# A change to a kernel

A Trainium2 kernel in raw Bass. Each change is traced through the code before it is run; then its result is given, and at the end why.

## The inputs

From the reference program:

~~~python
kernel_name = 'mk_xattn_ffn_d2_seqx_r4_c7b9ee'
~~~

The reference program's inputs, by name, type and shape:

~~~text
x: float32 [8, 256, 512]
ctx_2048: float32 [8, 256, 512]
L0_xattn_ssm_kernel: float32 [32, 512]
L0_xattn_D: float32 [32]
L0_ffn_router_w: float32 [512, 16]
L0_ffn_router_b: float32 [16]
L0_ffn_expert_w: float32 [512, 512]
L0_ffn_expert_b: float32 [512]
L1_xattn_Wh: float32 [4, 128, 128]
L1_xattn_wg_w: float32 [512, 512]
L1_xattn_wo_w: float32 [512, 512]
L1_xattn_gn_gamma: float32 [512]
L1_xattn_gn_beta: float32 [512]
L1_ffn_Wg: float32 [1408, 512]
L1_ffn_Wu: float32 [1408, 512]
L1_ffn_Wd: float32 [512, 1408]
L1_ffn_Wr: float32 [8, 512]
L1_ffn_Ag: float32 [8, 16, 512]
L1_ffn_Bg: float32 [8, 1408, 16]
L1_ffn_Au: float32 [8, 16, 512]
L1_ffn_Bu: float32 [8, 1408, 16]
L1_ffn_Ad: float32 [8, 16, 1408]
L1_ffn_Bd: float32 [8, 512, 16]
~~~

## The kernel

This version passes the check below. Parts that the changes do not touch are left out, as marked.

~~~python
from contextlib import ExitStack
import concourse.bass as bass
from concourse import mybir
F32 = mybir.dt.float32
F32R = mybir.dt.float32r
I32 = mybir.dt.int32
ALU = mybir.AluOpType
ACT = mybir.ActivationFunctionType
X_AXIS = mybir.AxisListType.X
P = 128
BATCH, SEQ, DIM = 8, 256, 512
TOKENS = BATCH * SEQ
TILES = TOKENS // P
KB = DIM // P
GROUP = 4
GROUPS = TILES // GROUP
GTOK = GROUP * P
EPS = 1e-5
GN_EPS = 1e-3
HEADS, HD = 32, 8
# ... lines 21 to 23 left out
EXPERTS = 16
CAPACITY = TOKENS // EXPERTS
BITS = 30
STEPS = BITS // 2
BIT_STEPS = 4
RHEADS = DIM // P
FE, RANK = 8, 16
DFF = 1408
CHUNKS = DFF // P
# ... lines 33 to 36 left out
def build(nc, x, ctx_in, taps, d_heads, consts, bits, rw, rb, ew, eb, wh, decay, wg, wo, gb,
# ... lines 38 to 48 left out
    with stack:
        start_of, primed = {}, []
        def sem(name, start=0):
            s = stack.enter_context(nc.semaphore(name))
            if start:
                start_of[s.name] = start
                primed.append((s, start))
            return s
        def sems(name, n, start=0):
            return [sem(f"{name}{i}", start) for i in range(n)]
        banks = stack.enter_context(nc.psum_tensor("banks", [P, 8, 512], F32))
        BASE = 16512
        CT_AT = BASE + 43008
        QT_AT, XH_AT, XL_AT, W_AT = (CT_AT + i * 32768 for i in (1, 2, 3, 4))
        def place(spot, *buffers):
            made = []
            for name, shape, dt in buffers:
                t = nc.alloc_sbuf_tensor_at(name, shape, dt, offset=spot)
                n = 4
                for s in shape[1:]:
                    n *= s
                spot += -(-n // 32) * 32
                made.append(t)
            assert spot <= BASE + 212832
            return made
        xres, cst, mhalf, stat6, mom, vare, rstd, nmr, gate = place(
# ... lines 75 to 77 left out
        xn, = place(BASE + 34816, ("xn", [P, GROUP, DIM], F32))
# ... lines 79 to 94 left out
        lg, st_, junk, eqs, scan, onesr, lsc, cnt, pre, met, over, vs = place(
            W_AT + 17408, ("lg", [P, TILES * EXPERTS], F32), ("st_", [P, 2 * P], F32), ("junk", [P, 3, 2 * P], F32),
            ("eqs", [P, 2 * P], F32), ("scan", [P, 2 * P], F32), ("onesr", [P, P], F32), ("lsc", [P, 2 * TILES], F32),
            ("cnt", [P, 8], F32), ("pre", [P, 8], I32), ("met", [P, 4], F32), ("over", [P, 1], F32),
            ("vs", [P, 16], F32))
# ... lines 100 to 103 left out
        ye, = place(XH_AT, ("ye", [P, KB * TOKENS], F32))
        xt, = place(XL_AT, ("xt", [P, KB * TOKENS], F32))
        ret, = place(XH_AT, ("ret", [P, TILES, DIM], F32))
        vh, vl, cch, ccl, whh, whl, grh, grl = place(
            QT_AT, ("vh", [P, TILES, P], F32R), ("vl", [P, TILES, P], F32R), ("cch", [P, 2, GTOK], F32R),
            ("ccl", [P, 2, GTOK], F32R), ("whh", [P, RHEADS, P], F32R), ("whl", [P, RHEADS, P], F32R),
            ("grh", [P, RHEADS, P], F32R), ("grl", [P, RHEADS, P], F32R))
        wht, = place(QT_AT, ("wht", [P, RHEADS, P], F32))
        mth, mtl, aw, ah, al, dmask, xxh, xxl = place(
# ... lines 113 to 125 stand in the diff
        lwf, = place(W_AT + 32256, ("lwf", [P, LW], F32))
        lwl, = place(W_AT + 32256, ("lwl", [P, LW], F32R))
        frc, = place(W_AT, ("frc", [P, KB, 2 * FE], F32R))
        ra0, = place(LW_AT + 4 * KB * FE, ("ra0", [P, 2, GTOK], F32))
        ra1, = place(W_AT + 32256 + 4 * KB * FE, ("ra1", [P, 2, GTOK], F32))
        xf, = place(XH_AT, ("xf", [P, GROUPS, 2, KB, GTOK], F32R))
        rhl, = place(XH_AT, ("rhl", [P, 2, 2, 4, GTOK], F32R))
        wst, guh, dnh, hf, silu, zf, zh, zl = place(
            CT_AT, ("wst", [P, 2, GU_W + DN_W], F32), ("guh", [P, 2, GU_W], F32R), ("dnh", [P, 2, DN_W], F32R),
# ... lines 135 to 141 left out
        rs2, rs1 = place(W_AT + 9216, ("rs2", [P, 2, GTOK], F32), ("rs1", [P, 2, GTOK], F32))
        spr, = place(CT_AT + 64512, ("spr", [2 * FE, 2 * P], F32))
        hot2, = place(W_AT + 1024 + 4096, ("hot2", [2 * FE, GTOK], F32))
        rs0, = place(W_AT + 19456, ("rs0", [P, 2, GTOK], F32))
        rt, rsm, rt8 = place(BASE + 34816, ("rt", [P, 6, TILES * FE], F32), ("rsm", [P, 5, TILES], F32),
                             ("rt8", [P, TILES * 4 * FE], F32))
        mk, = place(BASE + 34816, ("mk", [P, 4, GTOK], F32))
        r_made = (rs0, rs1, rs2, ra0)
# ... lines 150 to 155 stand in the diff
            return ap.rearrange("p (k n) -> p k n", k=KB)
        def turned_group(t, g):
            return t[:, :].rearrange("p (k n) -> p k n", k=KB)[:, :, bass.ts(g, GTOK)]
# ... lines 159 to 161 left out
            n = t.shape[2]
            return bass.AP(t[:, :, :].tensor, u * n + offset, [[t.shape[1] * n, P]] + dims)
# ... lines 164 to 170 stand in the diff
        kern_in, kern_ready, toep_written = sem("kern_in"), sem("kern_ready"), sem("toep_written")
        strip_in = sems("strip_in", 3)
# ... lines 173 to 176 left out
        o_turned, x_summed, pair_stats, pair_var, pair_pow, pair_rstd = (
            sem(n) for n in ("o_turned", "x_summed", "pair_stats", "pair_var", "pair_pow", "pair_rstd"))
        xn_ready, xn_turned, xth_ready, xtl_ready = (sem(n) for n in ("xn_ready", "xn_turned", "xth_ready", "xtl_ready"))
# ... lines 180 to 187 left out
        grh_ready, grl_ready, cch_ready, ccl_ready, xxh_ready, xxl_ready = (
            sem(n) for n in ("grh_ready", "grl_ready", "cch_ready", "ccl_ready", "xxh_ready", "xxl_ready"))
        m_done = sem("m_done")
        mv_done, sc_done = sems("mv_done", 2, 1), sems("sc_done", 2, 1)
        mth_ready, vh_ready = sem("mth_ready"), sem("vh_ready")
        mtl_ready, vl_ready = sems("mtl_ready", 2, 1), sems("vl_ready", 2, 1)
# ... lines 194 to 203 stand in the diff
            sem(n) for n in ("xfh_ready", "xfl_ready", "lf_out", "lf_copied", "lf_tok"))
        ra_done, ra_copied, r_vec, r_exp = (sem(n) for n in ("ra_done", "ra_copied", "r_vec", "r_exp"))
# ... lines 206 to 215 left out
        def raised(s):
            return start_of.get(s.name, 0)
        def hold(eng, s, value):
            eng.wait_ge(s, raised(s) + value)
            eng.sem_inc(passed, 1)
        def ln_stats(dve, st, g, src, ready, eps, wait=True):
            s = ln[st]
            dve.wait_ge(s["xn"], raised(s["xn"]) + GROUP * g)
            dve.sem_inc(passed, 1)
            for j in range(GROUP):
                ready(j)
                i = dve.bn_stats(stat6[:, j, :], src(j))
            i.then_inc(s["stats"], 1)
            dve.wait_ge(s["stats"], 2 * g + 1)
            dve.sem_inc(passed, 1)
            for j in range(GROUP):
                i = dve.bn_aggr(mom[:, j, :], stat6[:, j, :])
            i.then_inc(s["stats"], 1)
            dve.wait_ge(s["stats"], 2 * g + 2)
            dve.tensor_scalar(vare[:, 0, :], mom[:, :, 1], eps, None, ALU.add).then_inc(s["var"], 1)
            if wait:
                dve.wait_ge(s["rstd"], g + 1)
        def ln_apply(dve, st, j, src):
            dve.tensor_scalar(xn[:, j, :], src, mom[:, j, 0:1], rstd[:, j:j + 1],
                              ALU.subtract, ALU.mult).then_inc(ln[st]["xn"], 1)
# ... lines 241 to 243 left out
                pool.tensor_tensor(rstd[:, :], vare[:, 0, :], mhalf[:, :], ALU.pow).then_inc(ln[st]["rstd"], 1)
        def turn(pe, bank, src, signal):
            for k in range(KB):
                i = pe.transpose(banks[:, bank, k * P:(k + 1) * P], src[:, k, :], ident)
            i.then_inc(signal, 1)
        def product(pe, dst, wh_, wl_, mh_, ml_, first, last, check=False):
            pe.matmul(dst, wh_, mh_, start=first, stop=False, skip_group_check=check)
            pe.matmul(dst, wh_, ml_, start=False, stop=False, skip_group_check=check)
            return pe.matmul(dst, wl_, mh_, start=False, stop=last, skip_group_check=check)
        def after(eng, ends):
            for s, v in ends:
                eng.wait_ge(s, raised(s) + v)
        def heads(eng, start, first, second, weigh):
            start()
            for h in range(RHEADS - 1):
                second(h)
                first(h + 1)
                weigh(h)
            second(RHEADS - 1)
            weigh(RHEADS - 1)
        END_A = [(ct_copied, TILES), (qt_copied, TILES), (xa_turned, TILES)]
        END_CONV = [(conv_out, HEADS)]
# ... lines 266 to 285 stand in the diff
        def is_chunk(c, k):
            return isinstance(c, int) and c == k
        block = stack.enter_context(nc.Block())
        @block.sync
        def _(sp):
# ... lines 291 to 293 left out
            for g in range(GROUPS):
                for j in range(GROUP):
                    sp.wait_ge(c_in[j], raised(c_in[j]) + 16 * g)
                    sp.sem_inc(passed, 1)
                    sp.wait_ge(ctx_turned, raised(ctx_turned) + GROUP * g + j + 1 - GROUP)
                    sp.sem_inc(passed, 1)
                    sp.dma_start(cin[:, j, :], cr[GROUP * g + j]).then_inc(c_in[j], 16)
                if g == 0:
                    sp.wait_ge(kern_ready, 1)
                    sp.dma_start(bass.AP(toep, 0, [[P + DIM, HEADS], [1, P + DIM]]), kern[:, :]).then_inc(toep_written, 16)
# ... lines 304 to 308 left out
            for h in range(3, HEADS):
                sp.wait_ge(conv_done, h - 2)
                sp.dma_start(strip[:, h % 3, :], strip_of(h)).then_inc(strip_in[h % 3], 16)
                if h == 16:
# ... lines 313 to 320 stand in the diff
            for a, src in ((0, wr), (KB * FE, ag), (KB * FE + DIM, au), (KB * FE + 2 * DIM, bd)):
                sp.dma_start(lwf[:, a:a + src.shape[1]], src).then_inc(lw_in, 16)
            def load(n, u, c):
# ... lines 324 to 330 stand in the diff
                sp.wait_ge(xfl_ready, GROUP * g + GROUP)
                if g == 0:
                    sp.dma_start(spr[:, :], spread).then_inc(lw_in, 16)
# ... lines 334 to 369 left out
            def out_rows(i):
                for j in range(GROUP):
                    sp.wait_ge(xo_ready, raised(xo_ready) + GROUP * i + j + 1)
                    sp.dma_start(outr[GROUP * ORDER[i] + j], xres[:, GROUP * ORDER[i] + j, :]).then_inc(out_written, 16)
# ... lines 374 to 378 left out
        def _(pool):
# ... lines 380 to 419 left out
            def pair_root(n):
                s = slice(2 * (n % 2), 2 * (n % 2) + 2)
                pool.wait_ge(pair_var, n + 1)
                pool.tensor_tensor(rstd[:, s], vare[:, 0, s], mhalf[:, s], ALU.pow).then_inc(pair_pow, 1)
                pool.wait_ge(pair_pow, n + 1)
                pool.tensor_tensor(nmr[:, s], vare[:, 1, s], rstd[:, s], ALU.mult).then_inc(pair_rstd, 1)
            def low(h, q):
                pool.wait_ge(cch_ready, 4 * h + q + 1)
                pool.tensor_tensor(ccl[:, q % 2, :], ct[:, bass.ds(h * TOKENS + q * GTOK, GTOK)],
                                   f(cch[:, q % 2, :]), ALU.subtract).then_inc(ccl_ready, 1)
            for n in range(TILES // 2):
                pair_root(n)
            pool.wait_ge(whh_ready, 1)
            pool.tensor_tensor(whl[:, :, :], whf[:, :, :], f(whh[:, :, :]), ALU.subtract).then_inc(whl_ready, 1)
            low(0, 0)
            low(0, 1)
            for n in range(TILES // 2, TILES):
# ... lines 437 to 469 stand in the diff
                pool.tensor_tensor(gul[:, u, :], wst[:, u, 0:GU_W], f(guh[:, u, :]), ALU.subtract).then_inc(gul_ready, 1)
            def slot(i, c, u, half):
                n = CHUNKS * i + c
                pool.wait_ge(dnh_ready, n + 1)
                pool.tensor_tensor(dnl[:, u, :], wst[:, u, GU_W:], f(dnh[:, u, :]), ALU.subtract).then_inc(dnl_ready, 1)
# ... lines 475 to 485 left out
        def _(act):
# ... lines 487 to 512 left out
            def spread(h):
# ... lines 514 to 518 left out
                rows = y[:, :, 0:4 * HD].rearrange("p m (d i) -> p m d i", d=4)
# ... lines 520 to 525 left out
            for h in range(HEADS):
# ... lines 527 to 531 left out
                if h == 5:
                    act.wait_ge(wB_in, 80)
                    act.activation(ewh[:, :, :], ewf[:, :, :], ACT.Copy)
                    act.activation(ebx[0:64, :], ebb[0:64, :], ACT.Copy)
                    act.activation(rwc[:, :, 0:EXPERTS], rwf[:, :, :], ACT.Copy).then_inc(wB_high, 1)
            after(act, END_CONV)
            def apply(n):
                act.wait_ge(pair_rstd, n + 1)
                for i in (2 * n, 2 * n + 1):
# ... lines 541 to 547 stand in the diff
                act.activation(turned(xth, t), split(banks[:, 4 + t % 2, :]), ACT.Copy).then_inc(xth_ready, 1)
            def logits_out(g):
                act.wait_ge(lgt_out, g + 1)
                act.activation(lgt[:, g % 2, :], banks[0:2 * EXPERTS, 2, :], ACT.Copy).then_inc(lgt_copied, 1)
            def expert_out(t):
                act.wait_ge(yw_done, t + 1)
                act.activation(turned(ye, t), split(banks[:, 6 + t % 2, :]), ACT.Copy).then_inc(yw_copied, 1)
# ... lines 555 to 585 left out
            def high_x(h, q):
                high(xxh, xt, sc_done, h, q).then_inc(xxh_ready, 1)
# ... lines 588 to 596 left out
            def start():
                left = list(range(IN_SEARCH, TILES))
                for n in range(TILES // 2):
                    apply(TILES // 2 + n)
                    if left:
                        expert_out(left.pop(0))
                    keep_turned(2 * n)
                    keep_turned(2 * n + 1)
                    if n == 6:
                        evac_m(0, 0)
                    if n == 7:
                        evac_m(0, 1)
                act.wait_ge(xt_copied, TILES)
                high_x(0, 0)
                high_x(0, 1)
            def first(h):
# ... lines 613 to 617 left out
                act.activation(ah[:, :], aw[:, :], ACT.Copy).then_inc(ah_ready, 1)
                evac_m(h, 0)
                evac_m(h, 1)
            def second(h):
# ... lines 622 to 625 left out
                high_x(h, 2)
                evac_m(h, 2)
                high_x(h, 3)
# ... lines 629 to 684 stand in the diff
                act.wait_ge(lf_out, g + 1)
                act.activation(lgf[:, g % 2, :], banks[0:2 * FE, 6, :], ACT.Copy).then_inc(lf_copied, 1)
# ... lines 687 to 716 stand in the diff
            keep_a(1, 0)
            high_f(14)
# ... lines 719 to 725 left out
            def high_r(i):
                if i == 0:
                    act.wait_ge(xf_spilled, 32)
                for q in range(2):
                    act.wait_ge(rf_ready, 2 * i + q + 1)
                    act.activation(rhl[:, i % 2, 0, q:4:2, :], rf[:, q:4:2, :], ACT.Copy).then_inc(rh_ready, 1)
# ... lines 732 to 756 left out
        def _(pe):
# ... lines 758 to 885 left out
            def project(h, q):
# ... lines 887 to 894 left out
                for i in range(4):
                    a, b = i * P, (i + 1) * P
                    mm = product(pe, banks[:, 2 + u, a:b], cch[:, u, a:b], ccl[:, u, a:b],
                                 whh[:, h, :], whl[:, h, :], True, True)
                mm.then_inc(mv_done[u], 1)
            def scores(h, q):
# ... lines 901 to 907 left out
                for b in range(2):
                    o = b * SEQ
                    first, last = q == 0 and b == 0, q == 3 and b == 1
                    product(pe, banks[:, 4, 0:SEQ], mth[:, u, o:o + P], mtl[:, u, o:o + P],
                            xxh[:, u, o:o + SEQ], xxl[:, u, o:o + SEQ], first, last)
                    mm = product(pe, banks[:, 5, 0:SEQ], mth[:, u, o + P:o + SEQ], mtl[:, u, o + P:o + SEQ],
                                 xxh[:, u, o:o + SEQ], xxl[:, u, o:o + SEQ], first, last)
                mm.then_inc(sc_done[u], 1)
            def start():
                for n in range(TILES // 2):
                    expert_parts((5, 4, 4, 4, KB * TILES)[n] if n < 5 else 0)
                    if n == 5:
                        project(0, 0)
                    if n == 6:
                        project(0, 1)
                    turn_c(2 * n)
                    turn_c(2 * n + 1)
            def first(h):
                project(h, 0)
                project(h, 1)
            def second(h):
# ... lines 929 to 934 left out
            def weigh(h):
                pe.wait_ge(al_ready, raised(al_ready) + h + 1)
                pe.wait_ge(vl_ready[0], raised(vl_ready[0]) + 2 * h + 2)
                pe.wait_ge(vl_ready[1], raised(vl_ready[1]) + 2 * h + 2)
                pe.wait_ge(ro_vec, raised(ro_vec) + 2 * h)
                for o, bank in enumerate((6, 5, 4, 6)):
                    half, i = o // 2, o % 2
                    if o == 3:
                        pe.wait_ge(ro_act, raised(ro_act) + 2 * h + 1)
                    for t in range(2):
                        a = t * SEQ + half * P
                        mm = product(pe, banks[:, bank, :].rearrange("p (b e) -> p b e", b=4), ah[:, a:a + P], al[:, a:a + P],
# ... lines 947 to 989 stand in the diff
                if g == 0:
                    pe.wait_ge(lwl_ready, 2)
                else:
                    pe.wait_ge(lf_copied, g)
                for k in range(KB):
                    for half in range(2):
                        mm = pe.matmul(banks[0:2 * FE, 6, :], frc[:, k, :], xf[:, g, half, k, :],
                                       start=k == 0 and half == 0, stop=k == KB - 1 and half == 1)
                mm.then_inc(lf_out, 1)
            def by_token_f(g):
                pe.wait_ge(lf_copied, g + 1)
                for j in range(GROUP):
                    a = (GROUP * g + j) * FE
                    mm = pe.matmul(banks[:, 7, a:a + FE], lgf[:, g % 2, j * P:(j + 1) * P], both8, start=True, stop=True)
                mm.then_inc(lf_tok, 1)
            def lora_a(g, side, first=0, end=KB):
# ... lines 1006 to 1012 stand in the diff
                    mm = product(pe, banks[:, bank, :], lwh[:, o + k * P:o + (k + 1) * P], lwl[:, o + k * P:o + (k + 1) * P],
                                 xf[:, g, 0, k, :], xf[:, g, 1, k, :], k == 0, k == KB - 1)
                if end == KB:
                    mm.then_inc(ra_done, 1)
# ... lines 1017 to 1043 left out
            for j in range(GROUP):
                at = (GROUP * ORDER[0] + j) * 4 * FE
                mm = pe.transpose(banks[0:2 * FE, 5, j * P:(j + 1) * P], rt8[:, at:at + 2 * FE], ident)
            mm.then_inc(hot_turned, 1)
            for g in range(GROUPS):
                mm = pe.transpose(banks[:, 4, g * P:(g + 1) * P], rt8[:, g * P:(g + 1) * P], ident)
            mm.then_inc(hot_turned, 1)
            lora_a(3, 1)
            pe.wait_ge(hot_ready, 1)
            pe.wait_ge(lw_in, 80)
            for q in range(2):
                pe.wait_ge(ra_copied, 2 * 2 + q + 1)
                pe.matmul(banks[:, q, :], spr[:, q * P:(q + 1) * P], hot2[:, :], start=True, stop=True).then_inc(hot_turned, 1)
            def base(i, c, u):
                n = CHUNKS * i + c
# ... lines 1059 to 1062 left out
                for bank, o in ((6, 0), (7, DIM)):
# ... lines 1064 to 1067 left out
                    for k in range(KB):
                        a, b = o + k * P, o + (k + 1) * P
                        mm = product(pe, banks[:, bank, :], guh[:, u, a:b], gul[:, u, a:b],
# ... lines 1071 to 1082 left out
            def down(i, c, u, part):
                n = CHUNKS * i + c
                first, last = is_chunk(c, 0), is_chunk(c, CHUNKS - 1)
# ... lines 1086 to 1101 left out
                for s in (1, 2):
                    pe.wait_ge(hl_ready[s], raised(hl_ready[s]) + n + 1)
                    mm = product(pe, banks[:, 3 + s, :], dnh[:, u, DIM:], dnl[:, u, DIM:],
# ... lines 1105 to 1133 left out
        def _(dve):
# ... lines 1135 to 1148 left out
            for h in range(HEADS):
                u = h % 2
                y = banks[:, 4 * u:4 * u + 4, :].rearrange("p l (b c) -> p (l b) c", b=BATCH)
                rows = y[:, :, 0:4 * HD].rearrange("p m (d i) -> p m d i", d=4)
# ... lines 1153 to 1163 left out
                dve.tensor_reduce(head_cols(qt, h), view(pr, u, 0, [[HD * HD, MB], [HD, HD], [1, HD]]),
                                  X_AXIS, ALU.add).then_inc(conv_out, 1)
            after(dve, END_CONV)
            def add_conv(t):
                dve.wait_ge(o_turned, t + 1)
                dve.tensor_tensor(xres[:, t, :], xres[:, t, :], banks[:, t % 2, :], ALU.add).then_inc(x_summed, 1)
            def pair(n):
                s = 2 * (n % 2)
                if n >= 2:
                    dve.wait_ge(xn_ready, 2 * n - 2)
# ... lines 1174 to 1182 stand in the diff
                    i = dve.bn_aggr(mom[:, s + j, :], stat6[:, s + j, :])
# ... lines 1184 to 1190 stand in the diff
                    .then_inc(xtl_ready, 1)
            add_conv(0)
            add_conv(1)
            for n in range(TILES // 2):
                pair(n)
                if n == 0:
                    dve.wait_ge(wB_high, 1)
                    dve.tensor_tensor(ebx[32:64, :], ebb[32:64, :], f(ebx[32:64, :]), ALU.subtract).then_inc(wB_ready, 1)
# ... lines 1199 to 1332 left out
            def start():
                gated_sum(0)
                gated_sum(1)
                for n in range(TILES // 2):
                    pair(TILES // 2 + n)
                    if n < TILES // 2 - 1:
                        gated_sum(2 * n + 2)
                        gated_sum(2 * n + 3)
                low_m(0, 0)
                low_m(0, 1)
                low_x(0, 0)
                low_x(0, 1)
                dve.wait_ge(decay_in, 16)
            def first(h):
# ... lines 1347 to 1352 left out
            def second(h):
# ... lines 1354 to 1361 left out
            def weigh(h):
                if h == RHEADS - 1:
                    floor(h)
                    low_a(h)
                for half, bank in ((0, 5), (1, 6)):
                    dve.wait_ge(ao_done, raised(ao_done) + 4 * h + 2 * half + 2)
                    dve.sem_inc(passed, 1)
                    dve.tensor_copy(batches(ret_out)[:, 4:8, half, bass.ts(h, P)],
# ... lines 1370 to 1412 stand in the diff
                cols = slice(j * P, (j + 1) * P)
                dve.wait_ge(xfh_ready, t + 1)
                dve.tensor_tensor(xf[:, g, 1, :, cols], split(banks[:, 4 + t % 2, :]), f(xf[:, g, 0, :, cols]), ALU.subtract)\
                    .then_inc(xfl_ready, 1)
            def cut_gu(n, half, u):
# ... lines 1418 to 1426 stand in the diff
                low_f(t)
                if t == TILES - 3:
# ... lines 1429 to 1566 left out
    low = 1 << _np.arange(BITS - 2, -1, -2)
# ... lines 1568 to 1609 left out
~~~

## The check

Each version is built for the chip and then run in the instruction-level simulator with its race detector on. The run must end, and the outputs must be finite and agree with the reference within bounds. A version can fail by a data race, a semaphore race, a deadlock, NaN or inf, wrong values, a read of memory that it has not written, or a refusal by the build. The simulator fills memory that was never written with NaN and refuses most reads of bytes that still belong to an earlier tile.

## Change 1, to the kernel above

~~~diff
--- before.py
+++ after.py
@@ -113,13 +113,20 @@
             W_AT + 1024, ("mth", [P, 2, GTOK], F32R), ("mtl", [P, 2, GTOK], F32R), ("aw", [P, 2 * SEQ], F32),
             ("ah", [P, 2 * SEQ], F32R), ("al", [P, 2 * SEQ], F32R), ("dmask", [P, RHEADS, 2 * SEQ], F32),
             ("xxh", [P, 2, GTOK], F32R), ("xxl", [P, 2, GTOK], F32R))
-        wgf, wof, wgh, wgl, woh, wol, xeh, xel = place(
-            CT_AT, ("wgf", [P, KB, DIM], F32), ("wof", [P, KB, DIM], F32), ("wgh", [P, KB, DIM], F32R),
-            ("wgl", [P, KB, DIM], F32R), ("woh", [P, KB, DIM], F32R), ("wol", [P, KB, DIM], F32R),
-            ("xeh", [P, KB, GTOK], F32R), ("xel", [P, KB, GTOK], F32R))
+        wgf, = place(CT_AT, ("wgf", [P, KB, DIM], F32))
+        wgh, wgl = place(CT_AT + 8192, ("wgh", [P, KB, DIM], F32R), ("wgl", [P, KB, DIM], F32R))
+        wr0, = place(CT_AT, ("wr0", [P, KB, GTOK], F32))
+        wr1, woh, wol, xe1, xe2 = place(
+            CT_AT + 24576, ("wr1", [P, KB, GTOK], F32), ("woh", [P, KB, DIM], F32R), ("wol", [P, KB, DIM], F32R),
+            ("xe1", [P, KB, GTOK], F32R), ("xe2", [P, KB, GTOK], F32R))
+        xe0, = place(BASE + 34816, ("xe0", [P, KB, GTOK], F32R))
+        wof, = place(W_AT + 1024, ("wof", [P, KB, DIM], F32))
         zt, uh, ul, gbc = place(
             W_AT + 1024, ("zt", [P, KB, GTOK], F32), ("uh", [P, KB, GTOK], F32R), ("ul", [P, KB, GTOK], F32R),
             ("gbc", [P, 2 * KB], F32))
+        xtr, = place(XL_AT, ("xtr", [P, KB * TOKENS], F32R))
+        wk, xe = (wr0, wr1), (xe0, xe1, xe2, xe1)
+        W_BANKS = ((0, 1, 2, 3),) + 3 * ((7, 5, 4, 6),)
         LW = KB * FE + 2 * DIM + DIM
         LW_AT = W_AT + 25632
         lwh, = place(LW_AT, ("lwh", [P, LW], F32R))
@@ -150,6 +157,10 @@
         r_used = (rs2, ra0, ra1, ra0)
         def f(ap):
             return ap.bitcast(F32)
+        def xel(g, k):
+            return xtr[:, k * TOKENS + g * GTOK:k * TOKENS + (g + 1) * GTOK]
+        def xt_part(g, k):
+            return xt[:, k * TOKENS + g * GTOK:k * TOKENS + (g + 1) * GTOK]
         def turned(t, tile):
             return t[:, :].rearrange("p (k n) -> p k n", k=KB)[:, :, bass.ts(tile, P)]
         def split(ap):
@@ -164,7 +175,7 @@
         s_const = sem("const_in")
         s_set, pick_set = sem("small_set"), sem("pick_set")
         passed = sem("passed")
-        ln = {st: {k: sem(f"{st}_{k}", 1 if k == "xn" else 0) for k in ("stats", "var", "rstd", "xn")} for st in "AE"}
+        ln = {st: {k: sem(f"{st}_{k}", 1 if k == "xn" else 0) for k in ("stats", "var", "rstd", "xn")} for st in "A"}
         x_in, c_in = sems("x_in", 4), sems("c_in", 4, 16)
         ctx_turned, ct_copied = sem("ctx_turned", GROUP), sem("ct_copied", GROUP)
         xa_turned, qt_copied = sem("xa_turned", GROUP), sem("qt_copied", GROUP)
@@ -194,10 +205,11 @@
         a_read, a_abs, a_ready, ah_ready = sem("a_read", 1), sem("a_abs"), sem("a_ready"), sem("ah_ready")
         al_ready, ao_done = sem("al_ready", 1), sem("ao_done", 1)
         ro_act, ro_vec = sem("ro_act", 1), sem("ro_vec", 1)
-        wg_in, wo_in, wE_high, wE_ready = sem("wg_in"), sem("wo_in"), sem("wE_high"), sem("wE_ready")
-        xeh_ready, xel_ready, wt_done = sem("xeh_ready"), sem("xel_ready"), sem("wt_done", 1)
-        y_turned, zt_ready, zu_ready, uh_ready = sem("y_turned", GROUP), sem("zt_ready"), sem("zu_ready", 1), sem("uh_ready")
-        ul_ready, wo_done, x3_ready = sem("ul_ready", 1), sem("wo_done", GROUP), sem("x3_ready", GROUP)
+        wg_in, wo_in, wgh_ready, wgl_ready, woh_ready, wol_ready = (
+            sem(n) for n in ("wg_in", "wo_in", "wgh_ready", "wgl_ready", "woh_ready", "wol_ready"))
+        xeh_ready, xel_ready, wt_done, wr_ready = (sem(n) for n in ("xeh_ready", "xel_ready", "wt_done", "wr_ready"))
+        zt_ready, zu_ready, uh_ready, ul_ready = (sem(n) for n in ("zt_ready", "zu_ready", "uh_ready", "ul_ready"))
+        wo_done, x3_ready = sem("wo_done"), sem("x3_ready")
         lw_in, lwh_ready, lwl_ready = sem("lw_in"), sem("lwh_ready"), sem("lwl_ready")
         wst_in = sems("wst_in", 2)
         xfh_ready, xfl_ready, lf_out, lf_copied, lf_tok = (
@@ -266,20 +278,9 @@
         END_T = [(t_vec, T_GATED + 1), (yw_copied, TILES)]
         IN_SEARCH = 11
         END_D = [(ro_act, 2 * RHEADS), (ro_vec, 2 * RHEADS)]
-        END_E = [(x3_ready, TILES)]
         def batches(t):
             return t.rearrange("p (b t) e -> p b t e", t=2)
         ret_out = ret[:, :, :]
-        EARLY = 1
-        def gated(eng, start, turned_and_gate, out_rows):
-            start()
-            turned_and_gate(0, True)
-            with eng.Fori(1, GROUPS - 1, 1) as g:
-                turned_and_gate(g, True)
-                out_rows(g - 1)
-            turned_and_gate(GROUPS - 1, False)
-            out_rows(GROUPS - 2)
-            out_rows(GROUPS - 1)
         def chunks(eng, i, slot):
             for c in range(CHUNKS):
                 slot(i, c, (i + c) % 2, (CHUNKS * i + c) // 2)
@@ -313,8 +314,10 @@
                     sp.dma_start(whf[:, :, :], wh).then_inc(wh_in, 16)
             after(sp, END_T)
             sp.dma_start(dmask[:, :, :], decay).then_inc(decay_in, 16)
-            sp.wait_ge(ccl_ready, 4 * RHEADS)
+            sp.wait_ge(ccl_ready, 4)
             sp.dma_start(wgf[:, :, :], wg).then_inc(wg_in, 16)
+            for u in range(2):
+                sp.wait_ge(sc_done[u], raised(sc_done[u]) + 2 * RHEADS)
             sp.dma_start(wof[:, :, :], wo).then_inc(wo_in, 16)
             after(sp, END_D)
             sp.dma_start(gbc[:, :], gb).then_inc(wo_in, 16)
@@ -324,7 +327,7 @@
                 sp.wait_ge(dnl_ready, raised(dnl_ready) + n - 1)
                 sp.sem_inc(passed, 1)
                 sp.dma_start(wst[:, u, :], chunk_w[c]).then_inc(wst_in[u], 16)
-            sp.wait_ge(wE_ready, 2)
+            sp.wait_ge(xfl_ready, 1)
             load(0, 0, 0)
             load(1, 1, 1)
             for g in range(2):
@@ -437,33 +440,45 @@
                 pair_root(n)
             low(0, 2)
             low(0, 3)
-            with pool.Fori(1, RHEADS, 1) as h:
-                for q in range(4):
-                    low(h, q)
-            after(pool, END_D)
-            def rstd_e(g):
-                pool.wait_ge(ln["E"]["var"], g + 1)
-                pool.tensor_tensor(rstd[:, :], vare[:, 0, :], mhalf[:, :], ALU.pow).then_inc(ln["E"]["rstd"], 1)
-            def nothing(g):
-                pass
-            def low_xe(g):
-                pool.wait_ge(xeh_ready, g + 1)
-                pool.sem_inc(passed, 1)
-                pool.tensor_tensor(xel[:, :, :], turned_group(xt, g), f(xeh[:, :, :]), ALU.subtract)\
-                    .then_inc(xel_ready, 1)
-            def start():
-                rstd_e(0)
-                low_xe(0)
-            def prepare(g, more):
-                if more:
-                    rstd_e(g + 1)
-                    low_xe(g + 1)
-            gated(pool, start, prepare, nothing)
+            def low_xe(g, k):
+                pool.wait_ge(xeh_ready, KB * g + k + 1)
+                pool.wait_ge(xxl_ready, 4 * k + g + 1)
+                pool.tensor_tensor(xel(g, k), xt_part(g, k), f(xe[g][:, k, :]), ALU.subtract).then_inc(xel_ready, 1)
+            for h in range(1, RHEADS):
+                low(h, 0)
+                low(h, 1)
+                if h == 1:
+                    low_xe(0, 0)
+                if h == 2:
+                    pool.wait_ge(wg_in, 16)
+                    for k in range(KB):
+                        pool.tensor_copy(wgh[:, k, :], wgf[:, k, :]).then_inc(wgh_ready, 1)
+                    low_xe(0, 1)
+                if h == 3:
+                    for k in range(KB):
+                        pool.wait_ge(wgh_ready, k + 1)
+                        pool.tensor_tensor(wgl[:, k, :], wgf[:, k, :], f(wgh[:, k, :]), ALU.subtract).then_inc(wgl_ready, 1)
+                    low_xe(0, 2)
+                low(h, 2)
+                low(h, 3)
+            low_xe(0, 3)
+            for g in (1, 2):
+                for k in range(KB):
+                    low_xe(g, k)
+            for n in range(TILES, TILES + TILES // 2):
+                pair_root(n)
+                if n < TILES + KB:
+                    k = n - TILES
+                    pool.wait_ge(woh_ready, k + 1)
+                    pool.tensor_tensor(wol[:, k, :], wof[:, k, :], f(woh[:, k, :]), ALU.subtract).then_inc(wol_ready, 1)
+                if n == TILES + KB:
+                    for k in range(KB):
+                        low_xe(3, k)
             pool.wait_ge(lwh_ready, 1)
             pool.tensor_tensor(lwl[:, KB * FE:], lwf[:, KB * FE:], f(lwh[:, KB * FE:]), ALU.subtract).then_inc(lwl_ready, 1)
             pool.tensor_tensor(frc[:, :, FE:], lwf[:, 0:KB * FE].rearrange("p (k e) -> p k e", k=KB), f(frc[:, :, 0:FE]),
                                ALU.subtract).then_inc(lwl_ready, 1)
-            for n in range(TILES, TILES + TILES // 2):
+            for n in range(TILES + TILES // 2, 2 * TILES):
                 pair_root(n)
             def cut_gu(n, u):
                 pool.wait_ge(guh_ready, n + 1)
@@ -541,7 +556,8 @@
                     j = i % GROUP
                     if i >= GROUP:
                         act.wait_ge(xn_turned, i - GROUP + 1)
-                    act.activation(xn[:, j, :], xres[:, i % TILES, :], ACT.Identity,
+                    rows = ret if 2 * TILES <= i < 3 * TILES else xres
+                    act.activation(xn[:, j, :], rows[:, i % TILES, :], ACT.Identity,
                                    bias=nmr[:, j:j + 1], scale=rstd[:, j:j + 1]).then_inc(xn_ready, 1)
             def high(t):
                 act.wait_ge(xn_turned, t + 1)
@@ -629,56 +645,94 @@
                 evac_m(h, 3)
                 evac_v(h, 2)
                 evac_v(h, 3)
+            def high_xe(g, k):
+                act.activation(xe[g][:, k, :], xt_part(g, k), ACT.Copy).then_inc(xeh_ready, 1)
+            def keep_w(g, jb):
+                act.wait_ge(wt_done, KB * g + jb + 1)
+                if g >= 2:
+                    act.wait_ge(zu_ready, KB * (g - 2) + KB)
+                act.activation(wk[g % 2][:, jb, :], banks[:, W_BANKS[g][jb], :], ACT.Copy).then_inc(wr_ready, 1)
             def weigh(h):
                 if h == RHEADS - 1:
+                    act.wait_ge(mv_done[0], raised(mv_done[0]) + 2 * RHEADS)
+                    act.wait_ge(mv_done[1], raised(mv_done[1]) + 2 * RHEADS)
+                    for k in range(KB):
+                        high_xe(1, k)
                     act.wait_ge(a_ready, h + 1)
                     act.activation(ah[:, :], aw[:, :], ACT.Copy).then_inc(ah_ready, 1)
+                    for k in range(KB):
+                        high_xe(2, k)
+                    for jb in range(KB):
+                        keep_w(0, jb)
                 for half, bank in ((0, 6), (1, 4)):
                     act.wait_ge(ao_done, raised(ao_done) + 4 * h + 2 * half + 1)
                     act.sem_inc(passed, 1)
                     act.activation(batches(ret_out)[:, 0:4, half, bass.ts(h, P)],
                                    banks[:, bank, :].rearrange("p (b e) -> p b e", b=4), ACT.Copy).then_inc(ro_act, 1)
+                if h < 2:
+                    if h == 0:
+                        act.wait_ge(xn_turned, 2 * TILES)
+                    high_xe(0, 2 * h)
+                    high_xe(0, 2 * h + 1)
             heads(act, start, first, second, weigh)
-            after(act, END_D)
-            def high_x(g):
-                act.wait_ge(wt_done, raised(wt_done) + KB * g)
-                act.sem_inc(passed, 1)
-                act.activation(xeh[:, :, :], turned_group(xt, g), ACT.Copy).then_inc(xeh_ready, 1)
-            def start():
-                act.wait_ge(wg_in, 16)
-                act.activation(wgh[:, :, :], wgf[:, :, :], ACT.Copy).then_inc(wE_high, 1)
-                high_x(0)
-                act.wait_ge(wo_in, 32)
-                act.activation(woh[:, :, :], wof[:, :, :], ACT.Copy).then_inc(wE_high, 1)
-            def scaled(g, more):
-                act.wait_ge(ul_ready, raised(ul_ready) + GROUP * g)
+            act.wait_ge(ao_done, raised(ao_done) + 4 * RHEADS)
+            act.wait_ge(wo_in, 16)
+            for k in range(KB):
+                act.activation(woh[:, k, :], wof[:, k, :], ACT.Copy).then_inc(woh_ready, 1)
+            def scaled(g):
+                if g == 0:
+                    act.wait_ge(wol_ready, KB)
+                    act.wait_ge(wo_in, 32)
+                else:
+                    act.wait_ge(ul_ready, GROUP * g)
                 for j in range(GROUP):
-                    act.wait_ge(y_turned, raised(y_turned) + GROUP * g + j + 1)
+                    act.wait_ge(xn_turned, 2 * TILES + GROUP * g + j + 1)
                     for k in range(KB):
                         i = act.activation(zt[:, k, j * P:(j + 1) * P], banks[:, j, k * P:(k + 1) * P], ACT.Identity,
                                            bias=gbc[:, KB + k:KB + k + 1], scale=gbc[:, k:k + 1])
                     i.then_inc(zt_ready, 1)
-                if more:
-                    high_x(g + 1)
-                if isinstance(g, int) and g == 0:
-                    high_u(0)
-                    act.wait_ge(lw_in, 64)
-                    act.activation(lwh[:, KB * FE:], lwf[:, KB * FE:], ACT.Copy)
-                    act.activation(frc[:, :, 0:FE], lwf[:, 0:KB * FE].rearrange("p (k e) -> p k e", k=KB), ACT.Copy)\
-                        .then_inc(lwh_ready, 1)
             def high_u(g):
-                act.wait_ge(zu_ready, raised(zu_ready) + KB * g + KB)
+                act.wait_ge(zu_ready, KB * g + KB)
                 for j in range(GROUP):
                     a, b = j * P, (j + 1) * P
-                    act.wait_ge(wo_done, raised(wo_done) + GROUP * g + j + 1 - GROUP)
+                    if g > 0:
+                        act.wait_ge(wo_done, GROUP * (g - 1) + j + 1)
                     act.activation(uh[:, :, a:b], zt[:, :, a:b], ACT.Copy).then_inc(uh_ready, 1)
-            def out_rows(g):
-                if not isinstance(g, int) or g < GROUPS - 1:
-                    high_u(g + 1)
-            gated(act, start, scaled, out_rows)
+            apply(TILES)
+            keep_w(1, 0)
+            apply(TILES + 1)
+            keep_w(1, 1)
+            keep_w(1, 2)
+            keep_w(1, 3)
+            scaled(0)
+            apply(TILES + 2)
+            keep_w(2, 0)
+            apply(TILES + 3)
+            keep_w(2, 1)
+            high_u(0)
+            keep_w(2, 2)
+            keep_w(2, 3)
+            scaled(1)
+            apply(TILES + 4)
+            apply(TILES + 5)
+            for k in range(KB):
+                high_xe(3, k)
+            act.wait_ge(lw_in, 64)
+            act.activation(lwh[:, KB * FE:], lwf[:, KB * FE:], ACT.Copy)
+            act.activation(frc[:, :, 0:FE], lwf[:, 0:KB * FE].rearrange("p (k e) -> p k e", k=KB), ACT.Copy)\
+                .then_inc(lwh_ready, 1)
+            high_u(1)
+            for jb in range(KB):
+                keep_w(3, jb)
+            scaled(2)
+            apply(TILES + 6)
+            apply(TILES + 7)
+            high_u(2)
+            scaled(3)
+            high_u(3)
             def high_f(t):
                 g, j = divmod(t, GROUP)
-                act.wait_ge(xn_turned, 2 * TILES + t + 1)
+                act.wait_ge(xn_turned, 3 * TILES + t + 1)
                 act.activation(xf[:, g, 0, :, j * P:(j + 1) * P], split(banks[:, 4 + t % 2, :]), ACT.Copy)\
                     .then_inc(xfh_ready, 1)
             def logits_copied(g):
@@ -687,30 +741,30 @@
             def keep_a(g, side):
                 act.wait_ge(ra_done, 2 * g + side + 1)
                 act.activation(r_made[g][:, side, :], banks[:, 2 * (g % 2) + side, :], ACT.Copy).then_inc(ra_copied, 1)
-            apply(TILES)
-            apply(TILES + 1)
+            apply(TILES + 8)
+            apply(TILES + 9)
             high_f(0)
             high_f(1)
-            apply(TILES + 2)
+            apply(TILES + 10)
             high_f(2)
             high_f(3)
-            apply(TILES + 3)
+            apply(TILES + 11)
             high_f(4)
             high_f(5)
             logits_copied(0)
-            apply(TILES + 4)
+            apply(TILES + 12)
             high_f(6)
             high_f(7)
             keep_a(0, 0)
-            apply(TILES + 5)
+            apply(TILES + 13)
             high_f(8)
             high_f(9)
             logits_copied(1)
             keep_a(0, 1)
-            apply(TILES + 6)
+            apply(TILES + 14)
             high_f(10)
             high_f(11)
-            apply(TILES + 7)
+            apply(TILES + 15)
             high_f(12)
             high_f(13)
             logits_copied(2)
@@ -947,43 +1001,69 @@
                                      batches(vh[:, :, :])[:, 4 * i:4 * i + 4, t, :],
                                      batches(vl[:, :, :])[:, 4 * i:4 * i + 4, t, :], t == 0, t == 1)
                     mm.then_inc(ao_done, 1)
-            heads(pe, start, first, second, weigh)
-            after(pe, END_D)
-            def turned_and_gate(g, more):
+            def gate(g):
+                pe.wait_ge(wgl_ready, KB)
+                pe.wait_ge(xel_ready, KB * g + KB)
+                for jb in range(KB):
+                    if g == 0 and jb >= 2:
+                        pe.wait_ge(vl_ready[jb - 2], raised(vl_ready[jb - 2]) + 2 * RHEADS)
+                    if g == 1 and jb == 1:
+                        pe.wait_ge(ro_act, raised(ro_act) + 2 * RHEADS)
+                        pe.wait_ge(ro_vec, raised(ro_vec) + 2 * RHEADS)
+                    if g >= 2:
+                        pe.wait_ge(wr_ready, KB * (g - 1) + jb + 1)
+                    for k in range(KB):
+                        mm = product(pe, banks[:, W_BANKS[g][jb], :], wgh[:, k, jb * P:(jb + 1) * P],
+                                     wgl[:, k, jb * P:(jb + 1) * P], xe[g][:, k, :], xel(g, k), k == 0, k == KB - 1)
+                    mm.then_inc(wt_done, 1)
+            def weigh_last(h):
+                if h == RHEADS - 1:
+                    gate(0)
+                weigh(h)
+            heads(pe, start, first, second, weigh_last)
+            def turn_y(g):
                 for j in range(GROUP):
-                    pe.wait_ge(ln["E"]["xn"], raised(ln["E"]["xn"]) + GROUP * g + j + 1)
-                    if not isinstance(g, int) or g > 0:
+                    pe.wait_ge(xn_ready, 2 * TILES + GROUP * g + j + 1)
+                    if g == 0:
+                        pe.wait_ge(wr_ready, j + 1)
+                    else:
                         pe.wait_ge(zt_ready, GROUP * (g - 1) + j + 1)
-                        pe.wait_ge(x3_ready, raised(x3_ready) + GROUP * (g - 2) + j + 1)
-                    turn(pe, j, split(xn[:, j, :]), y_turned)
-                pe.wait_ge(wE_ready, 1)
-                pe.wait_ge(xel_ready, g + 1)
-                for jb in range(KB):
-                    pe.wait_ge(zu_ready, raised(zu_ready) + KB * g)
-                    for k in range(KB):
-                        mm = product(pe, banks[:, 4 + jb, :], wgh[:, k, jb * P:(jb + 1) * P], wgl[:, k, jb * P:(jb + 1) * P],
-                                     xeh[:, k, :], xel[:, k, :], k == 0, k == KB - 1)
-                    mm.then_inc(wt_done, 1)
+                    if g >= 2:
+                        pe.wait_ge(x3_ready, GROUP * (g - 2) + j + 1)
+                    turn(pe, j, split(xn[:, j, :]), xn_turned)
             def out_rows(g):
+                pe.wait_ge(wol_ready, KB)
                 for j in range(GROUP):
-                    pe.wait_ge(ul_ready, raised(ul_ready) + GROUP * g + j + 1)
-                    if not isinstance(g, int) or g < GROUPS - 1:
+                    pe.wait_ge(ul_ready, GROUP * g + j + 1)
+                    if g < GROUPS - 1:
                         pe.wait_ge(zt_ready, GROUP * (g + 1) + j + 1)
                     else:
-                        pe.wait_ge(x3_ready, raised(x3_ready) + GROUP * (g - 1) + j + 1)
+                        pe.wait_ge(x3_ready, GROUP * (g - 1) + j + 1)
                     for k in range(KB):
                         mm = product(pe, banks[:, j, :], uh[:, k, j * P:(j + 1) * P], ul[:, k, j * P:(j + 1) * P],
                                      woh[:, k, :], wol[:, k, :], k == 0, k == KB - 1)
                     mm.then_inc(wo_done, 1)
-                    if isinstance(g, int) and g == GROUPS - 1 and j > 0:
+                    if g == GROUPS - 1 and j > 0:
                         turn_f(2 * j - 2)
                         turn_f(2 * j - 1)
             def turn_f(t):
-                pe.wait_ge(xn_ready, 2 * TILES + t + 1)
+                pe.wait_ge(xn_ready, 3 * TILES + t + 1)
+                if t < 2:
+                    pe.wait_ge(wr_ready, KB * GROUPS)
                 if t >= 2:
                     pe.wait_ge(xfl_ready, t - 1)
                 turn(pe, 4 + t % 2, split(xn[:, t % GROUP, :]), xn_turned)
-            gated(pe, lambda: None, turned_and_gate, out_rows)
+            gate(1)
+            turn_y(0)
+            gate(2)
+            turn_y(1)
+            out_rows(0)
+            gate(3)
+            turn_y(2)
+            out_rows(1)
+            turn_y(3)
+            out_rows(2)
+            out_rows(3)
             A0, U0, B0 = KB * FE, KB * FE + DIM, KB * FE + 2 * DIM
             def logits_f(g):
                 pe.wait_ge(xfl_ready, GROUP * g + GROUP)
@@ -1006,7 +1086,7 @@
                 bank, o = 2 * (g % 2) + side, (A0, U0)[side]
                 if first == 0:
                     if g < 2:
-                        pe.wait_ge(x3_ready, raised(x3_ready) + TILES)
+                        pe.wait_ge(x3_ready, TILES)
                     else:
                         pe.wait_ge(ra_copied, 2 * (g - 2) + side + 1)
                 for k in range(first, end):
@@ -1174,9 +1254,10 @@
                 for j in range(2):
                     if n < TILES:
                         dve.wait_ge(x_summed, 2 * n + j + 1)
-                    else:
-                        dve.wait_ge(x3_ready, raised(x3_ready) + 2 * (n - TILES) + j + 1)
-                    i = dve.bn_stats(stat6[:, s + j, :], xres[:, (2 * n + j) % TILES, :])
+                    elif n >= TILES + TILES // 2:
+                        dve.wait_ge(x3_ready, 2 * n + j + 1 - 3 * TILES)
+                    rows = ret if TILES <= n < TILES + TILES // 2 else xres
+                    i = dve.bn_stats(stat6[:, s + j, :], rows[:, (2 * n + j) % TILES, :])
                 i.then_inc(pair_stats, 1)
                 dve.wait_ge(pair_stats, 2 * n + 1)
                 for j in range(2):
@@ -1184,7 +1265,8 @@
                 i.then_inc(pair_stats, 1)
                 dve.wait_ge(pair_stats, 2 * n + 2)
                 dve.tensor_scalar(vare[:, 1, s:s + 2], mom[:, s:s + 2, 0], -1.0, None, ALU.mult)
-                dve.tensor_scalar(vare[:, 0, s:s + 2], mom[:, s:s + 2, 1], EPS, None, ALU.add).then_inc(pair_var, 1)
+                eps = GN_EPS if TILES <= n < TILES + TILES // 2 else EPS
+                dve.tensor_scalar(vare[:, 0, s:s + 2], mom[:, s:s + 2, 1], eps, None, ALU.add).then_inc(pair_var, 1)
             def low(t):
                 dve.wait_ge(xth_ready, t + 1)
                 dve.tensor_tensor(turned(xtl, t), split(banks[:, 4 + t % 2, :]), f(turned(xth, t)), ALU.subtract)\
@@ -1370,43 +1452,27 @@
                                     banks[:, bank, :].rearrange("p (b e) -> p b e", b=4)).then_inc(ro_vec, 1)
             heads(dve, start, first, second, weigh)
             after(dve, END_D)
-            def norm_e(g):
-                ln_stats(dve, "E", g, lambda j: ret[:, GROUP * g + j, :], lambda j: None, GN_EPS)
-                for j in range(GROUP):
-                    dve.wait_ge(y_turned, raised(y_turned) + GROUP * g + j + 1 - GROUP)
-                    ln_apply(dve, "E", j, ret[:, GROUP * g + j, :])
-            def start():
-                norm_e(0)
-                dve.wait_ge(wE_high, 1)
-                dve.tensor_tensor(wgl[:, :, :], wgf[:, :, :], f(wgh[:, :, :]), ALU.subtract).then_inc(wE_ready, 1)
-                dve.wait_ge(wE_high, 2)
-                dve.tensor_tensor(wol[:, :, :], wof[:, :, :], f(woh[:, :, :]), ALU.subtract).then_inc(wE_ready, 1)
+            def gated_features(g):
+                for jb in range(KB):
+                    dve.wait_ge(wr_ready, KB * g + jb + 1)
+                    dve.wait_ge(zt_ready, GROUP * g + GROUP)
+                    dve.scalar_tensor_tensor(zt[:, jb, :], wk[g % 2][:, jb, :], 0.0, zt[:, jb, :], ALU.max, ALU.mult)\
+                        .then_inc(zu_ready, 1)
             def low_u(g, j):
                 a, b = j * P, (j + 1) * P
                 dve.wait_ge(uh_ready, GROUP * g + j + 1)
                 dve.tensor_tensor(ul[:, :, a:b], zt[:, :, a:b], f(uh[:, :, a:b]), ALU.subtract).then_inc(ul_ready, 1)
-            def gated_features(g, more):
-                if more:
-                    norm_e(g + 1)
-                for jb in range(KB):
-                    dve.wait_ge(wt_done, raised(wt_done) + KB * g + jb + 1)
-                    dve.wait_ge(zt_ready, GROUP * g + GROUP)
-                    dve.scalar_tensor_tensor(zt[:, jb, :], banks[:, 4 + jb, :], 0.0, zt[:, jb, :], ALU.max, ALU.mult)\
-                        .then_inc(zu_ready, 1)
-                if isinstance(g, int) and g == 0:
-                    for j in range(GROUP):
-                        low_u(0, j)
             def out_rows(g):
                 for j in range(GROUP):
-                    if isinstance(g, int) and g == GROUPS - 1:
-                        pair(TILES + j)
+                    if g == GROUPS - 1:
+                        pair(TILES + 8 + j)
                         if j >= 2:
                             low_f(2 * j - 4)
                             low_f(2 * j - 3)
-                    dve.wait_ge(wo_done, raised(wo_done) + GROUP * g + j + 1)
+                    dve.wait_ge(wo_done, GROUP * g + j + 1)
                     dve.tensor_tensor(xres[:, GROUP * g + j, :], xres[:, GROUP * g + j, :], banks[:, j, :], ALU.add)\
                         .then_inc(x3_ready, 1)
-                    if not isinstance(g, int) or g < GROUPS - 1:
+                    if g < GROUPS - 1:
                         low_u(g + 1, j)
             def low_f(t):
                 g, j = divmod(t, GROUP)
@@ -1418,9 +1484,24 @@
                 dve.wait_ge(wst_in[u], 16 * half + 16)
                 dve.wait_ge(up_ready, raised(up_ready) + 3 * n - 3)
                 dve.tensor_copy(guh[:, u, :], wst[:, u, 0:GU_W]).then_inc(guh_ready, 1)
-            gated(dve, start, gated_features, out_rows)
+            for n in range(4):
+                pair(TILES + n)
+            gated_features(0)
+            for j in range(GROUP):
+                low_u(0, j)
+            pair(TILES + 4)
+            pair(TILES + 5)
+            gated_features(1)
+            out_rows(0)
+            pair(TILES + 6)
+            pair(TILES + 7)
+            gated_features(2)
+            out_rows(1)
+            gated_features(3)
+            out_rows(2)
+            out_rows(3)
             for n in range(4, TILES // 2):
-                pair(TILES + n)
+                pair(TILES + 8 + n)
                 low_f(2 * n - 4)
                 low_f(2 * n - 3)
             for t in range(TILES - 4, TILES):
~~~

### Trace

1. Hunks in order.
   - Placement: `wgf`, `wgh`, `wgl`, `wr0`, `wr1` go over `ct`; `woh`, `wol`, `xe1`, `xe2` over the `QT_AT` area; `xe0` over `xn`; `wof` over `mth`/`mtl`; `xtr` aliases `xt`; `W_BANKS` is added.
   - Helpers `xel(g,k)` and `xt_part(g,k)`.
   - Semaphores: the `E` set, `y_turned`, `wE_*` are removed; `wgh_ready`, `wgl_ready`, `woh_ready`, `wol_ready`, `wr_ready` are added, and several start at 0 now.
   - `gated` and `END_E` are removed.
   - SP: `wgf` loads after `ccl_ready` 4, `wof` after all `sc_done`, and weight chunks after `xfl_ready` 1.
   - Pool: the head loop is unrolled with `low_xe`, `wgh`, `wgl`; then `pair_root(16..23)` with `wol` and `low_xe(3,k)`.
   - ACT: `apply` reads `ret` for the middle tiles; `high_xe`, `keep_w`, `woh`, `scaled`, `high_u` form a straight sequence.
   - PE: `gate`, `turn_y`, `out_rows`, with `gate(0)` before the last `weigh`.
   - DVE: `pair` covers the `ret` rows with `GN_EPS`; `gated_features` reads `wk`.

2. Overlay on `ct`. One head takes 8192 bytes. `wgf` covers head 0, and `ccl_ready` 4 means `low(0,3)` is done, each `low` having waited for `cch_ready`. `wgh` covers head 1 and is written at h=2; `wgl` covers head 2 and is written at h=3. Each region's head has already been cut. `wr1` covers head 3, written after every projection. `wr0` covers `wgf`, written after `wt_done`, which follows `wgl_ready` 4. These are ordered.

3. Overlay on `QT_AT`. `vh` and `vl` are 8192 bytes each, `cch` plus `ccl` 8192, and the four weight pieces 8192. So `woh`=`vh`, `wol`=`vl`, `xe1`=`cch`/`ccl`, `xe2`=`whh`..`grl`. ACT waits `mv_done` at raised+8 on both sides before `high_xe(1,k)`, and `ao_done` raised+16 before `woh`. Lines 887-894 are left out, but the increment stands on the last product of `project`. No fault shows.

4. `xe0` over `xn`: is `xn` still being turned? `act.wait_ge(xn_turned, 2 * TILES)` is 32, all tiles of pairs 0..15. The next writer of `xn`, `apply(16)`, follows `keep_w(0,3)`, hence `gate(0)`.

5. The in-place `xel`. `low_xe(g,k)` waits `xeh_ready` 4g+k+1 and `xxl_ready` 4k+g+1, so both earlier readers of that part have finished. Input and output are the same elements. The output view is F32R, as PE needs, and all operands are in SBUF, legal for Pool.

6. Head-phase waits on Pool. At h=1, `low_xe(0,0)` waits for ACT's `weigh(0)`, which follows `first(1)`; Pool has already given `low(1,0)` and `low(1,1)`. At h=3, `low_xe(0,2)` needs `xeh_ready` 3, given in `weigh(1)`, before ACT's `first(3)`. After the loop, `low_xe(1,k)` needs 5..8 and `low_xe(2,k)` needs 9..12, from `weigh(3)`. `gate(0)` needs `xel_ready` 4 only. No cycle appears here.

7. PSUM. `gate(0)` uses banks 0,1, whose readers precede the last scores' low parts (the waits in 901-907 are left out), and 2,3 after `vl_ready` at raised+8. `gate(1)` starts in bank 7, last used by the expert outputs, which ACT emptied before any `high_x`. Banks 5,4,6 come after `ro_act` and `ro_vec` at raised+8.

8. `wo_in`. SP issues `wof` with 16, then waits `END_D`, then issues `gbc` with 16 on the same semaphore. ACT now runs `act.wait_ge(wo_in, 16)` before reading `wof`; the removed code waited 32. `END_D` says nothing about `wof`, and ACT's last `ro_act` comes before that wait. The Trainium skill's DMA page states that completion is not FIFO per issuing engine and that increments of two DMAs in flight on one semaphore mix. So `gbc` can help meet the 16: a possible semaphore race, dependent on `wof` still being in flight.

9. The second Pool loop, `for n in range(TILES, TILES + TILES // 2)`, is n=16..23.
   - n=16: `pair_root(16)` waits `pair_var` 17, raises `pair_rstd` to 17, then waits `woh_ready` 1. ACT makes all `woh` copies before `apply(16)`, so this proceeds.
   - n=17, 18, 19: `pair_rstd` reaches 18, 19, 20; `wol_ready` reaches 4. `pair(18)` needs `xn_ready` 34 from `apply(16)`, and `pair(19)` needs 36 from `apply(17)`. Both come.
   - n=20: `pair_root(20)` raises `pair_rstd` to 21. `n == TILES + KB` is 20, so `low_xe(3, 0)` comes next.

10. What does `low_xe(3,0)` need? `pool.wait_ge(xeh_ready, KB * g + k + 1)` is 13. ACT has raised it 4 times in `weigh(0)`/`weigh(1)` and 8 in `weigh(3)`: 12. The thirteenth is `high_xe(3, 0)`.

11. Where does ACT make it? After `scaled(1)`, the order is `apply(TILES + 4)`, `apply(TILES + 5)`, then `high_xe(3, k)`. `apply(20)` waits `pair_rstd` 21, available. `apply(21)` waits `act.wait_ge(pair_rstd, n + 1)`, 22. The twenty-second increment is made by `pair_root(21)`, which is Pool's n=21 trip, placed after the `low_xe(3,k)` loop of n=20.

12. Could a count offset break this cycle? `pair_rstd` gets one increment per `pair_root`: 8 for n=0..7, 8 for n=8..15, then n=16..20, total 21. It is not among the primed semaphores as far as printed, and its earlier use with `n + 1` agrees with a start of 0. `xeh_ready` is made by `sem(n)` with start 0 and only `high_xe` raises it. DVE is not the limit: `pair(21)` needs `xn_ready` 40, given by `apply(19)`, so `pair_var` 22 arrives. Pool waits for ACT and ACT waits for Pool, on every timing.

13. The rest. PE stops in `gate(3)` at `xel_ready` 16, a consequence. The tail, with `apply(24..31)`, `xn_turned` 48+t+1 and `x3_ready` 2n+j+1-48, counts consistently: n=24 gives 1.

14. Weighing. The cycle of steps 10 to 12 is certain whatever the schedule: Pool holds at `xeh_ready` 13 and ACT at `pair_rstd` 22. The `wo_in` race of step 8 comes earlier but depends on timing and on how its two increments are judged. The forecast is a deadlock, with the semaphore race as the main alternative.

Verdict before the run: it deadlocks (chance of passing: 3 in 100).

### Result

The version failed with a semaphore race.

~~~text
SemaphoreRace: SP (I-330) increments semaphore 192:wo_in from 16 to 32 and is not ordered after Activation (I-2379)'s wait for it >= 16, which can be met by SP (I-327) (incremented it to 16) and also by this update: on hardware the wait may pass after either.
~~~

## Trying a fix

Step 8: SP's `gbc` update (I-330, `wo_in` 16 to 32) is unordered against Activation's wait for 16 (I-2379), meant for `wof` (I-327). SP must wait for 16 before issuing `gbc`. Steps 9 to 12's deadlock also stands; `low_xe(3, k)` must follow `pair_root(21)`.

~~~diff
--- before.py
+++ after.py
@@ -321,4 +321,5 @@
             sp.dma_start(wof[:, :, :], wo).then_inc(wo_in, 16)
             after(sp, END_D)
+            sp.wait_ge(wo_in, 16)
             sp.dma_start(gbc[:, :], gb).then_inc(wo_in, 16)
             for a, src in ((0, wr), (KB * FE, ag), (KB * FE + DIM, au), (KB * FE + 2 * DIM, bd)):
@@ -472,5 +473,5 @@
                     pool.wait_ge(woh_ready, k + 1)
                     pool.tensor_tensor(wol[:, k, :], wof[:, k, :], f(woh[:, k, :]), ALU.subtract).then_inc(wol_ready, 1)
-                if n == TILES + KB:
+                if n == TILES + KB + 1:
                     for k in range(KB):
                         low_xe(3, k)
~~~

With the new SP wait, the second increment follows the increment that the wait for 16 counts, so only `wof` can satisfy it. At n=21, Pool raises `pair_rstd` to 22 before waiting for `xeh_ready` 13; ACT passes `apply(21)` and reaches `high_xe(3, 0)`. PE then gets `xel_ready` 16, and no later count closes a cycle. No buffer or semaphore is added. The remaining risk is an overlay or wait in left-out lines that the first fault hid. Chance of passing: 82 in 100.

The patched version passed the check.

The run confirms that both hunks together pass, not on a chip; neither was tested alone. The new wait cures the race: ACT's wait for 16 can be met by `wof` only. It gives up the overlap of the `wof` load with `gbc` and with the `lwf` loads queued behind it on SP. Moving `low_xe(3, k)` by one trip keeps the change's plan. Each "must" of the try names one cure of several: a semaphore of its own for `gbc`, or ACT's first wait kept at 32, would also remove the race, and `high_xe(3, k)` placed before `apply(TILES + 5)` would also break the cycle (none of these was run). No other printed place needs mending.

## Why change 1 failed

The message reports a breach of this rule: an increment that a `>=` wait did not count, but that can help meet it in place of one that it counted, must be ordered after the wait, or after the increments that the wait counted. `END_D` supplies neither: ACT's last `ro_act` comes before its wait for 16, and nothing in `END_D` follows the completion of the `wof` load.

The deadlock's rule: a wait must not stand ahead of the engine's own increment on which the awaited engine depends to make the awaited increment.

A chip can be harmed by the race. The Trainium skill's DMA page says that two DMAs in flight on one semaphore can fill a count together before the first has landed. ACT could then read stale `wof`, if that load is still in flight (not run). The earlier kernel was protected by `act.wait_ge(wo_in, 32)`, the total of both loads, before either was used.

The trace in hindsight. Step 8 found the fault with the right lines, but called it "a possible semaphore race, dependent on `wof` still being in flight". Step 14 then ranked it below the deadlock. The checker's verdict depends only on missing order, and step 8 had already shown that `END_D` gives none. The race was certain, and ACT meets `act.wait_ge(wo_in, 16)` before `apply(TILES)`, so well before the cycle.

The deadlock of steps 9 to 12 holds on recount: 12 of the 13 increments of `xeh_ready` and 21 of the 22 of `pair_rstd` are given. The race masked it, so no run showed it. The patched version lacks the cycle, because `if n == TILES + KB + 1:` lets `pair_root(21)` come first.

To carry over. When a wait that covered the total of two DMAs on one semaphore is split into a wait for the first alone, check that the second increment is ordered after that wait or after the first increment. If it is ordered after neither, the check rejects the kernel whatever the timing.
